# A change to a kernel

A Trainium2 kernel in raw Bass. Each change is traced through the code before it is run; then its result is given, and at the end why.

## The inputs

From the reference program:

~~~python
kernel_name = 'mk_metaformer_d1_conv_nhwc1024_r4_d81d26'
~~~

The reference program's inputs, by name, type and shape:

~~~text
x: float32 [1, 64, 32, 256]
L0_conv_pairs: float32 [1, 32, 32, 32]
L0_conv_ln_m_g: float32 [64]
L0_conv_ln_m_b: float32 [64]
L0_conv_ln_p_g: float32 [32]
L0_conv_ln_p_b: float32 [32]
L0_conv_Wq: float32 [64, 64]
L0_conv_Wk: float32 [64, 64]
L0_conv_Wv: float32 [64, 64]
L0_conv_Wg: float32 [64, 64]
L0_conv_bg: float32 [64]
L0_conv_Wb: float32 [32, 8]
L0_conv_Wo: float32 [64, 64]
L0_conv_bo: float32 [64]
L0_ffn_router_w: float32 [256, 8]
L0_ffn_router_b: float32 [8]
L0_ffn_gate_w: float32 [8, 256, 512]
L0_ffn_gate_b: float32 [8, 512]
L0_ffn_up_w: float32 [8, 256, 512]
L0_ffn_up_b: float32 [8, 512]
L0_ffn_down_w: float32 [8, 512, 256]
L0_ffn_down_b: float32 [8, 256]
~~~

## The kernel

This version passes the check below. Parts that the changes do not touch are left out, as marked.

~~~python
import concourse.bass as bass
from concourse import mybir
from contextlib import ExitStack
D_MODEL = 64
N_SEQ = 32
L_COL = 256
HEADS = 8
D_HEAD = D_MODEL // HEADS
P_DIM = 32
EXPERTS = 8
FF = 512
P = 128
N_HALF = N_SEQ // 2
QUADS = N_HALF // 4
L_HALF = L_COL // 2
GROUP = 4
CHUNK = 16
PAIR = 2 * CHUNK
PAIRS = L_COL // PAIR
TOK = CHUNK * N_SEQ
VCOL = D_HEAD + 1
Q_SCALE = float(D_HEAD) ** -0.5
TOKENS = D_MODEL * N_SEQ
TILES = TOKENS // P
TOP_K = 2
SLOTS = P
BLOCKS = (TOKENS * TOP_K + EXPERTS * (SLOTS - 1)) // SLOTS
BODY = (BLOCKS - 3) // 4
W_EXP = 2 * 2 * FF + (FF // P) * L_COL
# ... lines 30 to 32 left out
PIECE = ASSIGN // PIECES
EPS_COL = 1e-6
EPS_TOK = 1e-5
def build(nc, x, pairs, ln_m_g, ln_m_b, ln_p_g, ln_p_b, Wq, Wk, Wv, Wg, bg, Wb, Wo, bo,
          router_w, router_b, gate_w, gate_b, up_w, up_b, down_w, down_b, out):
    fp32, fp16, i32 = mybir.dt.float32, mybir.dt.float16, mybir.dt.int32
    ALU, ACT, AX = mybir.AluOpType, mybir.ActivationFunctionType, mybir.AxisListType
    ctx = ExitStack()
    with ctx:
        def sb(name, shape, dt=fp32):
            return ctx.enter_context(nc.sbuf_tensor(name, shape, dt))
        def sem(name):
            return ctx.enter_context(nc.semaphore(name))
        x_rows = sb("x_rows", [P, N_HALF, L_COL])
        z_stack = sb("z_stack", [P, L_COL, N_SEQ], fp16)
        w_exp = sb("w_exp", [P, EXPERTS * 2 * W_EXP], fp16)
        w_stage = sb("w_stage", [P, 3, W_PIECE])
        kq = sb("kq", [P, GROUP * TOK + 2 * TOK])
# ... lines 51 to 55 left out
        g_pre = sb("g_pre", [P, 2 * 4 * D_MODEL])
        att_n = sb("att_n", [P, 4, 2, D_MODEL])
# ... lines 58 to 62 left out
        ident_h = sb("ident_h", [P, P], fp16)
        ones_h = sb("ones_h", [P, P], fp16)
        w_hi = sb("w_hi", [P, 4 * D_MODEL], fp16)
        w_lo = sb("w_lo", [P, 4 * D_MODEL], fp16)
        bias_t = sb("bias_t", [64, 2 * P], fp16)
        pick = sb("pick", [64, P], fp16)
# ... lines 69 to 74 stand in the diff
        wo_half2 = sb("wo_half2", [P, 2, D_MODEL])
        center = gate[:, 1, 0:P]
# ... lines 77 to 84 stand in the diff
        q_sb = [kq[:, GROUP * TOK + TOK * i:GROUP * TOK + TOK * (i + 1)] for i in range(2)]
# ... lines 86 to 108 stand in the diff
        neg_mean = g_pre[:, 96:112]
# ... lines 110 to 119 stand in the diff
        minus_mean = gate[:, 1, P:2 * P]
        wo_half = g_pre[:, 128:192]
        z_flat = z_stack[:].rearrange("p l n -> p (l n)")
        z_stack_v = z_stack[:].rearrange("p (a l) (h n) -> p a l h n", a=2, h=2)
        xn = z_stack[:].rearrange("p l n -> p (l n)").bitcast(fp32).rearrange("p (n l) -> p n l", n=N_HALF)
# ... lines 125 to 184 left out
        def steps(eng, signal):
            count = [0]
            def step(ins):
                ins.then_inc(signal, 1)
                count[0] += 1
                eng.wait_ge(signal, count[0])
                return count[0]
# ... lines 192 to 200 stand in the diff
            rden_ready norm_ready gate_ready gate_one gated_ready x1_ready w_hi_done w_hi_pool w_lo_done
# ... lines 202 to 211 left out
        def _(sp):
# ... lines 213 to 225 left out
            def load_weights(e):
                parts = (gate_w[e].rearrange("(c p) i -> p c i", p=P), up_w[e].rearrange("(c p) i -> p c i", p=P),
                         down_w[e].rearrange("(c p) l -> p c l", p=P))
                for k in range(3):
                    if e >= 1:
                        if k < 2:
                            sp.wait_ge(s["w_hi_done"], 2 * (e - 1) + k + 1)
                        sp.wait_ge(s["w_lo_done"], 3 * (e - 1) + k + 1)
                    c = 2 if k < 2 else 4
# ... lines 235 to 248 stand in the diff
                if j >= 1 and j + 3 < PAIRS:
                    copy_tokens(j + 3)
                load_weights(j + 1)
            o_view = out[0:TOKENS, :].rearrange("(d h n) l -> h d n l", h=2, n=N_HALF)
            for part in range(2):
                sp.wait_ge(s["x1_ready"], 1 + PAIRS // 2 * (part + 1))
                cols = slice(L_HALF * part, L_HALF * (part + 1))
# ... lines 256 to 287 left out
        def _(pool):
            const = steps(pool, s["const_p"])
# ... lines 290 to 294 left out
            eye(ident_h[:])
            for h in range(2):
                rows = pick[32 * h:32 * h + 32, :].rearrange("p (u n) -> p u n", u=4)
                const(pool.memset(rows, 0.0))
                const(pool.affine_select(out=rows, in_=rows, compare_op=ALU.not_equal, fill=1.0, base=0,
# ... lines 300 to 311 stand in the diff
            for b in range(2):
                ones(pool.memset(v_t[:, b, :], 0.0))
# ... lines 314 to 324 stand in the diff
            def split_weights():
                prep(pool.tensor_tensor(w_lo[0:64, :], w_fold[0:64, :], w_hi[0:64, :], ALU.subtract))
# ... lines 327 to 344 stand in the diff
            def weights_low(e, pieces):
                for k in pieces:
                    pool.wait_ge(s["w_hi_done"], 2 * e + k + 1)
                    hi = w_exp[:, bass.ds(e * 2 * W_EXP + k * W_PIECE, W_PIECE)]
                    lo = w_exp[:, bass.ds(e * 2 * W_EXP + W_EXP + k * W_PIECE, W_PIECE)]
                    pool.tensor_tensor(lo, w_stage[:, k, :], hi, ALU.subtract).then_inc(s["w_lo_done"], 1)
# ... lines 351 to 440 left out
        def _(pe):
# ... lines 442 to 445 left out
            def fold_vectors():
                pe.wait_ge(s["par_in"], 16 * N_PAR)
# ... lines 448 to 452 left out
                for c in range(2):
# ... lines 454 to 514 stand in the diff
                for k, ready in ((0, "q_ps"), (1, "k_ps")):
                    for w, st in ((w_hi, True), (w_lo, False)):
                        for c in range(2):
                            mm = pe.matmul(bank[4 + k][64 * c:64 * c + 64, :], w[:, 64 * k:64 * k + 64],
                                           z[:, TOK * c:TOK * c + TOK], start=st, stop=not st)
                    mm.then_inc(s[ready], 1)
            def values(j, z):
                pe.wait_ge(s["q_ready"], j + 1)
                for t in range(8):
                    for w, st in ((w_hi, True), (w_lo, False)):
                        mm = pe.matmul(bank[4][:, D_MODEL * t:D_MODEL * t + D_MODEL],
                                       z[:, P * t:P * t + P], w[:, 128:192], start=st, stop=not st)
                mm.then_inc(s["v_ps"], 1)
            def gates(j, z):
                pe.wait_ge(s["k_ready"], GROUP * (j + 1))
                for w, st in ((w_hi, True), (w_lo, False)):
                    for c in range(2):
                        mm = pe.matmul(bank[5][64 * c:64 * c + 64, :], w[:, 192:256],
# ... lines 533 to 535 left out
            def scores(j, par, first=False):
                pe.wait_ge(s["k_ready"], GROUP * (j + 1))
                if not first:
                    pe.wait_ge(s["sub_ready"], 2 * j)
                for c in range(2):
                    for g in range(2):
                        pe.matmul(bank[2 * c + g], pick[:],
                                  bias_t[:, P * g:P * g + P].unsqueeze(1).broadcast_to([64, 4, P]),
                                  start=True, stop=False, skip_group_check=True)
                for q in range(4):
                    for u in range(4):
                        i = 4 * q + u
                        for c in range(2):
                            for g in range(2):
                                r0 = 64 * c + 32 * g
                                mm = pe.matmul(bank[2 * c + g][32 * u:32 * u + 32, P * q:P * q + P],
                                               q_sb[par][r0:r0 + 32, 32 * i:32 * i + 32],
                                               k_exp[r0:r0 + 32, :, 32 * i:32 * i + 32],
                                               start=False, stop=True, skip_group_check=True)
                mm.then_inc(s["s_ps"], 1)
# ... lines 556 to 575 left out
            def project_out(j):
                pe.wait_ge(s["gated_ready"], j + 1)
                turned = att_t[:].rearrange("p (u q h n) -> p h q u n", u=4, q=4, h=2)
                for c in range(2):
                    for h in range(2):
                        mm = pe.matmul(bank[7][64 * h:64 * h + 64, 256 * c:256 * c + 256], wo_half2[:, c, :],
                                       turned[:, h], start=True, stop=True)
                mm.then_inc(s["wo_ps"], 1)
            def pe_step(j, par, first=False):
# ... lines 585 to 593 left out
                attend(j, 0, par, first=first)
# ... lines 595 to 606 stand in the diff
                pe_step(2 * i + 2, 0)
            def router_tokens(c, k):
                if c == 1:
                    pe.wait_ge(s["rt_sb"], k + 1)
                for t in range(4):
                    mm = pe.transpose(bank[k][:, P * t:P * t + P], x_rows[:, 4 * k + t, P * c:P * c + P], ident[:])
                mm.then_inc(s["rt_ps"], 1)
            def router_logits(c, k):
                pe.wait_ge(s["rt_sb"], 4 * c + k + 1)
                mm = pe.matmul(bank[4][32 * k:32 * k + 32, :], rw_pad[:, c, :], x_t[c][k], start=(c == 0),
# ... lines 617 to 666 left out
            GU = [[bank[0], bank[1]], [bank[2], bank[3]]]
            XT, HT, YB = bank[4], bank[5], bank[6]
# ... lines 669 to 743 left out
            pe_block(2 * BODY, 1, more=1)
# ... lines 745 to 793 stand in the diff
                    act.wait_ge(s["ones_ready"], N_ONES)
                if j >= 2:
                    act.wait_ge(s["av_ps"], 2 * (j - 1))
                for u in range(GROUP):
                    rows = slice(32 * u, 32 * u + 32)
                    act.activation(v_tile[j % 2][rows, :, :, u, 0:D_HEAD],
                                   bank[4][rows, :].rearrange("p (t h c) -> p t h c", t=8, h=HEADS),
                                   ACT.Copy).then_inc(s["v_ready"], 1)
            def gate_tanh(j):
# ... lines 803 to 805 left out
                act.activation(gate[:, j % 2, :], bank[5], ACT.Tanh, bias=gb_col, scale=0.5)\
                    .then_inc(s["gate_ready"], 1)
            def queries_out(j):
                act.wait_ge(s["q_ps"], j + 1)
                if j >= 2:
                    act.wait_ge(s["s_ps"], j - 1)
                act.activation(q_sb[j % 2], bank[4], ACT.Identity, bias=qb_col, scale=Q_SCALE)\
                    .then_inc(s["q_ready"], 1)
            def keys_out(j):
                act.wait_ge(s["k_ps"], j + 1)
                if j >= 1:
                    act.wait_ge(s["s_ps"], j)
                for h in range(GROUP):
                    act.activation(k_exp[:, h, :], bank[5], ACT.Identity, bias=kb_head[:, h:h + 1],
                                   scale=head_mask[:, h:h + 1]).then_inc(s["k_ready"], 1)
            def exps(j, c):
                act.wait_ge(s["sub_ready"], 2 * j + c + 1)
                act.activation(s_exp[:, c, :, :], s_exp[:, c, :, :], ACT.Exp).then_inc(s["exp_ready"], 1)
            def weights_high(e, k):
                act.wait_ge(s[f"w_in{k}"], 16 * (e + 1))
                act.activation(w_exp[:, bass.ds(e * 2 * W_EXP + k * W_PIECE, W_PIECE)], w_stage[:, k, :],
                               ACT.Copy).then_inc(s["w_hi_done"], 1)
            def act_step(j):
# ... lines 829 to 836 left out
                if more:
# ... lines 838 to 845 stand in the diff
                act_step(j)
            def tokens_out(c, k):
                act.wait_ge(s["rt_ps"], 4 * c + k + 1)
                act.activation(x_t[c][k], bank[k][:], ACT.Copy).then_inc(s["rt_sb"], 1)
# ... lines 850 to 852 left out
            tokens_out(0, 3)
            def normalised(n):
                act.activation(xn[:, n, :], x_rows[:, n, :], ACT.Identity, bias=neg_mean[:, n:n + 1],
                               scale=rs_col[:, n:n + 1]).then_inc(s["xn_act"], 1)
            act.activation(sd_tok[:, 1:2], sd_tok[:, 0:1], ACT.Sqrt).then_inc(s["table_loaded"], 1)
            tokens_out(1, 0)
# ... lines 859 to 865 stand in the diff
            for n in range(TILES - 4):
                normalised(n)
            act.wait_ge(s["shift_ready"], 1)
            act.activation(r_exp, r_exp, ACT.Exp).then_inc(s["prob_ready"], 1)
            act.activation(sd_tok[:, 1:2], sd_tok[:, 0:1], ACT.Silu).then_inc(s["table_loaded"], 1)
            def tokens_high(b, par, first=False):
                act.wait_ge(s["xt_ps"], b + 1)
                if not first:
                    act.wait_ge(s["gu_ps"], 2 * (b - 1))
                act.activation(x_hi[par], bank[4][:, 0:L_COL].rearrange("p (c t) -> p c t", c=2),
                               ACT.Copy).then_inc(s["xh_ready"], 1)
# ... lines 877 to 907 left out
        def _(dve):
            step = steps(dve, s["dve_step"])
            n_v = [0]
# ... lines 911 to 923 stand in the diff
                    step(last)
# ... lines 925 to 934 stand in the diff
            step(dve.tensor_scalar(small_i[:, 1:2], small_i[:, 0:1], 3, 3, ALU.logical_shift_right, ALU.bitwise_and))
# ... lines 936 to 944 stand in the diff
                dve.wait_ge(s["stats_ready"], done + len(rows))
                for n in rows:
                    dve.bn_aggr(mv[:, n, :], bn[:, n, :]).then_inc(s["mean_ready"], 1)
            for q in range(QUADS):
# ... lines 949 to 1018 stand in the diff
                                  AX.X, ALU.max).then_inc(s["max_ready"], 1)
            def soften(j, c):
# ... lines 1021 to 1023 left out
                rows = "p g (a m) -> p (g a) m"
# ... lines 1025 to 1057 left out
            def dve_step(j):
# ... lines 1059 to 1068 left out
                soften(j, 1)
# ... lines 1070 to 1076 stand in the diff
            normalise(PAIRS - 1, 0)
# ... lines 1078 to 1080 left out
            dve.tensor_copy(rw_pad[:, :, 0:EXPERTS], rw_sb).then_inc(s["rw_ready"], 1)
# ... lines 1082 to 1086 left out
            for n in range(TILES // 2, TILES):
                dve.bn_stats(bn2[:, n, 0:6], x_rows[:, n, head]).then_inc(s["stats_ready"], 1)
            add_rows(PAIRS - 1)
            dve.wait_ge(s["x1_ready"], 1 + PAIRS)
            for n in range(TILES):
                dve.bn_stats(bn2[:, n, 6:12], x_rows[:, n, tail]).then_inc(s["stats_ready"], 1)
            dve.wait_ge(s["stats_ready"], 3 * TILES)
# ... lines 1094 to 1107 stand in the diff
            step(dve.tensor_scalar(spare_row, spare_row, float(TOKENS + 1), None, ALU.add))
            dve.wait_ge(s["lt_ps"], 1)
            all_experts = [P, TILES, EXPERTS]
            rev_b = rev_f.unsqueeze(1).broadcast_to(all_experts)
# ... lines 1112 to 1262 left out
~~~

## The check

Each version is built for the chip and then run in the instruction-level simulator with its race detector on. The run must end, and the outputs must be finite and agree with the reference within bounds. A version can fail by a data race, a semaphore race, a deadlock, NaN or inf, wrong values, a read of memory that it has not written, or a refusal by the build. The simulator fills memory that was never written with NaN and refuses most reads of bytes that still belong to an earlier tile.

## Change 1, to the kernel above

~~~diff
--- before.py
+++ after.py
@@ -69,6 +69,8 @@
         head_mask = sb("head_mask", [P, GROUP])
         kb_head = sb("kb_head", [P, GROUP])
         small = sb("small", [P, 218])
+        tok_s = sb("tok_s", [P, 2, 4, 32])
+        pair_c = sb("pair_c", [P, 64])
         small_i = sb("small_i", [P, 2], i32)
         maxes = sb("maxes", [P, 2, 2 * CHUNK])
         rden = sb("rden", [P, 2, 32])
@@ -77,8 +79,9 @@
         before = k_lo[:, 384:512]
         banks = ctx.enter_context(nc.psum_tensor("bank", [P, 8, 512], fp32))
         bank = [banks[:, i, :] for i in range(8)]
-        centred = [(bank[i], bank[i + 1]) for i in (0, 2, 6, 0)]
-        stacked = [(bank[i], bank[i + 1]) for i in (4, 4, 4, 6)]
+        order = (0, 2, 1, 3)
+        stages = [(h, q) for h in range(2) for q in order]
+        stacked = [bank[k] for k in range(QUADS)] + [bank[6 + k % 2] for k in range(QUADS)]
         et_flat = e_t[:].rearrange("p a b c -> p (a b c)")
         se_flat = s_exp[:].rearrange("p a b c -> p (a b c)")
         k_exp = kq[:, 0:GROUP * TOK].rearrange("p (h t) -> p h t", h=GROUP)
@@ -86,23 +89,28 @@
         z_pair = [z_two[:, i, :] for i in range(2)]
         qe_words = kq[:, 0:GROUP * TOK]
         ve_flat = v_flat[:, 0:3072]
-        spare = [w_exp[:, 2 * W_EXP * e:2 * W_EXP * (e + 1)].bitcast(fp32) for e in (EXPERTS - 2, EXPERTS - 1)]
-        z_words = spare[1][:, 0:2048]
-        par_flat = spare[1][:, 2048:]
+        spare = [w_exp[:, 2 * W_EXP * e:2 * W_EXP * (e + 1)].bitcast(fp32) for e in (EXPERTS - 3, EXPERTS - 2, EXPERTS - 1)]
+        z_words = spare[2][:, 0:2048]
+        par_flat = spare[2][:, 2048:]
         x_col = [t[:, 1024 * i:1024 * (i + 1)].rearrange("p (n l) -> p n l", n=4)
                  for t, i in ((et_flat, 0), (et_flat, 1), (z_words, 1))]
         x_col = [[t[:, n, :] for n in range(4)] for t in x_col]
         x_col.append([t[:, L_COL * n:L_COL * (n + 1)] for t in (gate[:, 0, :], att_t) for n in range(2)])
-        squares = [se_flat[:, 512 * h:512 * (h + 1)] for h in range(2)]
-        z_tok = [se_flat[:, 1024 + 512 * h:1024 + 512 * (h + 1)] for h in range(2)]
-        z_parts = [z_words.bitcast(fp16)[:, 1024 * h:1024 * (h + 1)].rearrange("p (t s d) -> p t s d", t=8, s=2) for h in range(2)]
+        squares = [se_flat[:, TOK * k:TOK * (k + 1)] for k in range(QUADS)]
+        z_tok = [kq[:, TOK * k:TOK * (k + 1)] for k in range(QUADS)]\
+            + [et_flat[:, TOK * k:TOK * (k + 1)] for k in range(QUADS)]
+        z_parts = [spare[0][:, TOK * k:TOK * (k + 1)] for k in range(6)]\
+            + [z_words[:, TOK * k:TOK * (k + 1)] for k in range(2)]
+        z_parts = [z.bitcast(fp16).rearrange("p (t s d) -> p t s d", t=8, s=2) for z in z_parts]
         w_raw = par_flat[:, 0:256]
         w_fold = par_flat[:, 256:512]
-        pair_g = par_flat[0:32, 512:544]
-        pair_b = par_flat[0:32, 544:576]
-        wb_sb = par_flat[0:32, 768:776]
-        pr = [spare[0][0:32, 1024 * i:1024 * (i + 1)].rearrange("p (i c) -> p i c", c=P_DIM) for i in range(3)]
-        pair_s = att_n[0:32].rearrange("p u c v -> p (u c v)")
+        pr = [spare[1][:, 256 * i:256 * (i + 1)].rearrange("p (i c) -> p i c", c=P_DIM) for i in range(2)]
+        pair_g, pair_b = pair_c[:, 0:1], pair_c[:, 1:2]
+        wb_sb = pair_c[:, 2:10]
+        pair_mv = pair_c[:, 16:32].rearrange("p (j s) -> p j s", s=2)
+        pair_sd, pair_r, pair_t = (pair_c[:, 32 + 8 * i:40 + 8 * i] for i in range(3))
+        eps_col, eps_tok = pair_c[:, 12:13], pair_c[:, 13:14]
+        bn_pair = g_pre[:, 320:368].rearrange("p (j s) -> p j s", s=6)
         bn = g_pre[:, 0:96].rearrange("p (n s) -> p n s", s=6)
         bn2 = g_pre[:, 128:320].rearrange("p (n s) -> p n s", s=12)
         mv = small[:, 0:32].rearrange("p (n s) -> p n s", s=2)
@@ -110,10 +118,10 @@
         g_col, b_col, bo_col, bg_col, qb_col, kb_col, vb_col, gb_col = (small[:, 144 + i:145 + i] for i in range(8))
         v_tile = [v_t[:, i, :].rearrange("p (t h b c) -> p t h b c", t=8, h=HEADS, b=GROUP) for i in range(2)]
         N_TABLES = 11
-        N_CONST, N_PAR, N_CENTER, N_ONES, N_PREP = 10, 18, 5, 2 + 2 * 4, 1 + 1 + 1 + 1 + 2
+        N_CONST, N_PAR, N_CENTER, N_ONES, N_PREP = 10, 18, 7, 2 + 2 * 4, 1 + 1 + 1 + 1 + 2
         var_col, sd_col, rs_col, tmp_col = (small[:, 32 + 16 * i:48 + 16 * i] for i in range(4))
-        sum_tok, var_tok, sd_tok = (small[:, 96 + 16 * i:112 + 16 * i] for i in range(3))
-        rs_tok, tmp_tok = (small[:, 160 + 16 * i:176 + 16 * i] for i in range(2))
+        sd_tok = small[:, 96:112]
+        sum_tok, sd_all, rs_tok, tmp_tok = ([tok_s[:, h, i, :] for h in range(2)] for i in range(4))
         rw_sb = small[:, 192:208].rearrange("p (c e) -> p c e", c=2)
         rb_row = small[:, 208:216]
         spare_row = small[:, 216:217]
@@ -192,9 +200,9 @@
             return step
         names = """
             const_p const_v z_in0 z_in1 dve_step x_in0 x_in1 x_in2 x_in3 par_in pairs_in pair_par_in r_in
-            w_in0 w_in1 w_in2 w_prep ones_ready pair_v pool_pair root_in root_out table_loaded
-            stats_ready mean_ready negm_ready xcol_dve xcol_act cen_ready sq_ready
-            ztok_ready zhi_ready zlo_ready zlo_last ztr_ready zst0 zst1 zst_last
+            w_in0 w_in1 w_in2 w_prep ones_ready pair_v pool_pair root_out table_loaded
+            stats_ready mean_ready negm_ready xcol_dve xcol_act cen_ready sq_ready sum_ready pair_stats
+            ztok_ready zhi_ready zlo_pool zlo_dve ztr_ready zst_act zst_dve
             pe_prep pe_bias vec_copied bias_copied
             q_ps k_ps v_ps g_ps s_ps av_ps at_ps wo_ps
             q_ready k_ready max_ready sub_ready exp_ready et_ready v_ready
@@ -235,14 +243,15 @@
                     sp.dma_start(w_stage[:, k, :].rearrange("p (c i) -> p c i", c=c),
                                  parts[k]).then_inc(s[f"w_in{k}"], 16)
             def copy_tokens(j):
+                if j == 4:
+                    sp.wait_ge(s["zst_dve"], 1 + QUADS)
                 if j >= 4:
                     sp.wait_ge(s["g_ps"], j - 1)
                 sp.dma_start(z_pair[j % 2], z_flat[:, PAIR * N_SEQ * j:PAIR * N_SEQ * (j + 1)])\
                     .then_inc(s[f"z_in{j % 2}"], 16)
             load_weights(0)
-            sp.wait_ge(s["zst_last"], 1)
-            sp.wait_ge(s["zst0"], QUADS)
-            sp.wait_ge(s["zst1"], QUADS - 1)
+            sp.wait_ge(s["zst_act"], QUADS - 1)
+            sp.wait_ge(s["zst_dve"], 1)
             copy_tokens(2)
             copy_tokens(3)
             for j in range(PAIRS - 1):
@@ -300,12 +309,11 @@
                                          pattern=[[0, 4], [-1, N_SEQ]], channel_multiplier=1))
             const(pool.memset(wo_half2[:], 0.0))
             const(pool.iota(small_i[:, 0:1], pattern=[[0, 1]], base=0, channel_multiplier=1))
-            mean_b = pair_s[:, 0:32].unsqueeze(2).broadcast_to([32, N_SEQ, P_DIM])
-            rstd_b = pair_s[:, 64:96].unsqueeze(2).broadcast_to([32, N_SEQ, P_DIM])
+            mean_b = pair_mv[:, :, 0:1].broadcast_to([P, 8, P_DIM])
+            rstd_b = pair_r.unsqueeze(2).broadcast_to([P, 8, P_DIM])
             pair = steps(pool, s["pool_pair"])
-            pool.wait_ge(s["pair_v"], 1)
+            pool.wait_ge(s["pair_stats"], 16)
             pair(pool.tensor_tensor(pr[0], pr[0], mean_b, ALU.subtract))
-            pair(pool.tensor_tensor(pr[1], pr[0], pr[0], ALU.mult))
             prep = steps(pool, s["w_prep"])
             prep(pool.memset(w_lo[64:128, :], 0.0))
             ones = steps(pool, s["ones_ready"])
@@ -314,11 +322,8 @@
             for t in v_tile:
                 for u in range(4):
                     ones(pool.memset(t[32 * u:32 * u + 32, :, :, u, D_HEAD], 1.0))
-            pool.wait_ge(s["pair_par_in"], 48)
-            pool.wait_ge(s["pair_v"], 2)
+            pool.wait_ge(s["pair_v"], 1)
             pair(pool.tensor_tensor(pr[0], pr[0], rstd_b, ALU.mult))
-            pair(pool.tensor_tensor(pr[0], pr[0], pair_g.unsqueeze(1).broadcast_to([32, N_SEQ, P_DIM]), ALU.mult))
-            pair(pool.tensor_tensor(pr[0], pr[0], pair_b.unsqueeze(1).broadcast_to([32, N_SEQ, P_DIM]), ALU.add))
             def prepare_weights():
                 pool.wait_ge(s["par_in"], 16 * N_PAR)
                 prep(pool.tensor_scalar(w_fold, w_raw, g_col, None, ALU.mult))
@@ -327,18 +332,13 @@
                 for b in range(2):
                     rows = slice(64 * b, 64 * b + 64)
                     prep(pool.tensor_scalar(wo_half2[rows, b, :], wo_half[rows, :], 0.5, None, ALU.mult))
-            for q in range(QUADS):
-                for h in range(2 if q < QUADS - 1 else 1):
-                    t = 2 * q + h
-                    pool.wait_ge(s["zhi_ready"], t + 1)
-                    pool.tensor_tensor(z_parts[h][:, :, 1, :], z_tok[h].rearrange("p (t d) -> p t d", t=8),
-                                       z_parts[h][:, :, 0, :], ALU.subtract).then_inc(s["zlo_ready"], 1)
-                if q == 0:
-                    prepare_weights()
-                if q == 1:
-                    prep(pool.tensor_copy(w_hi[:], w_fold))
-                if q == 2:
-                    split_weights()
+            prepare_weights()
+            prep(pool.tensor_copy(w_hi[:], w_fold))
+            split_weights()
+            for k in range(0, 2 * QUADS, 2):
+                pool.wait_ge(s["zhi_ready"], k + 1)
+                pool.tensor_tensor(z_parts[k][:, :, 1, :], z_tok[k].rearrange("p (t d) -> p t d", t=8),
+                                   z_parts[k][:, :, 0, :], ALU.subtract).then_inc(s["zlo_pool"], 1)
             def gate_plus_one(j):
                 pool.wait_ge(s["gate_ready"], j + 1)
                 pool.tensor_scalar(gate[:, j % 2, :], gate[:, j % 2, :], 1.0, None, ALU.add).then_inc(s["gate_one"], 1)
@@ -454,61 +454,51 @@
                     mm = pe.matmul(bank[7][:, 8:16], minus_mean, rw_sb[:, c, :], start=(c == 0), stop=(c == 1))
                 mm.then_inc(s["pe_prep"], 1)
             def pair_bias():
-                pe.wait_ge(s["pair_v"], 3)
-                out_v = bank[2][0:32, 0:HEADS * N_SEQ].rearrange("p (h i) -> p h i", i=N_SEQ)
+                pe.wait_ge(s["pair_v"], 2)
+                pe.wait_ge(s["pair_par_in"], 12 * 16)
                 for i in range(N_SEQ):
-                    mm = pe.matmul(out_v[:, :, i], pr[2][:, i, :], wb_sb, start=True, stop=True)
+                    rows = slice(32 * (i // 8), 32 * (i // 8) + 32)
+                    out_v = bank[6][rows, 0:64].rearrange("p (h i) -> p h i", i=8)
+                    mm = pe.matmul(out_v[:, :, i % 8], pr[1][rows, i % 8, :], wb_sb[rows, :], start=True, stop=True)
                 mm.then_inc(s["pe_bias"], 1)
-            def centre(q):
-                if q == 1:
-                    pe.wait_ge(s["xcol_act"], 4)
-                else:
-                    pe.wait_ge(s["xcol_dve"], 4 * max(q, 1))
-                if q == 0:
-                    pe.wait_ge(s["const_v"], N_CENTER)
-                for h in range(2):
+            def centre(k):
+                h, q = stages[k]
+                if k < QUADS:
+                    pe.wait_ge(s["xcol_act"] if q == 1 else s["xcol_dve"], {0: 4, 2: 8, 1: 4, 3: 10}[q])
                     if q == 3:
-                        pe.wait_ge(s["ztok_ready"], h + 1)
-                    for i in range(4):
-                        mm = pe.matmul(centred[q][h][:, P * i:P * i + P],
-                                       x_col[q][i][:, L_HALF * h:L_HALF * h + L_HALF], center,
-                                       start=True, stop=True)
-                    mm.then_inc(s["cen_ready"], 1)
-            def stack_tokens(q):
-                for h in range(2):
-                    if q == QUADS - 1 and h == 1:
-                        pe.wait_ge(s["zlo_last"], 1)
-                    else:
-                        pe.wait_ge(s["zlo_ready"], 2 * q + h + 1)
-                    if 1 <= q < QUADS - 1:
-                        pe.wait_ge(s[f"zst{h}"], q)
-                    dst = stacked[q][h][:].bitcast(fp16)
-                    for t in range(8):
-                        mm = pe.transpose(dst[:, P * t:P * t + P], z_parts[h][:, t, :, :].rearrange("p s d -> p (s d)"),
-                                          ident_h[:])
-                    mm.then_inc(s["ztr_ready"], 1)
+                        pe.wait_ge(s["xcol_act"], 6)
+                if k == QUADS + 2:
+                    pe.wait_ge(s["bias_copied"], 8)
+                if k == QUADS + 3:
+                    pe.wait_ge(s["vec_copied"], 1)
+                for i in range(4):
+                    mm = pe.matmul(bank[k][:, P * i:P * i + P], x_col[q][i][:, L_HALF * h:L_HALF * h + L_HALF],
+                                   center, start=True, stop=True)
+                mm.then_inc(s["cen_ready"], 1)
+            def stack_tokens(k):
+                pe.wait_ge(s["zlo_dve"] if k % 2 else s["zlo_pool"], k // 2 + 1)
+                if k >= QUADS + 2:
+                    pe.wait_ge(s["zst_dve"], k - QUADS)
+                dst = stacked[k].bitcast(fp16)
+                for t in range(8):
+                    mm = pe.transpose(dst[:, P * t:P * t + P], z_parts[k][:, t, :, :].rearrange("p s d -> p (s d)"),
+                                      ident_h[:])
+                mm.then_inc(s["ztr_ready"], 1)
             pe.wait_ge(s["const_p"], N_CONST)
             pe.wait_ge(s["const_v"], N_CENTER)
-            centre(0)
-            centre(1)
-            centre(2)
-            stack_tokens(0)
-            centre(3)
-            stack_tokens(1)
-            pe.wait_ge(s["ztok_ready"], 4)
             pair_bias()
-            pe.wait_ge(s["ztok_ready"], 6)
             fold_vectors()
-            stack_tokens(2)
-            stack_tokens(3)
+            for k in range(2 * QUADS):
+                centre(k)
+            for k in range(QUADS):
+                stack_tokens(k)
             def tokens_of(j, par):
                 return z_flat[:, PAIR * N_SEQ * j:PAIR * N_SEQ * (j + 1)] if isinstance(j, int) else z_pair[par]
             def project(j, z, first=False):
                 if first:
                     pe.wait_ge(s["w_prep"], N_PREP)
-                    pe.wait_ge(s["zst0"], QUADS)
-                    pe.wait_ge(s["zst1"], QUADS - 1)
-                    pe.wait_ge(s["zst_last"], 1)
+                    pe.wait_ge(s["zst_act"], QUADS - 1)
+                    pe.wait_ge(s["zst_dve"], 1)
                 else:
                     pe.wait_ge(s["v_ready"], GROUP * j)
                     pe.wait_ge(s["gate_ready"], j)
@@ -595,12 +585,13 @@
                 scores(j + 1, 1 - par)
                 gates(j + 1, z)
                 attend(j, 1, par)
-            pe.wait_ge(s["bias_copied"], 2)
             z = tokens_of(0, 0)
             project(0, z, first=True)
             values(0, z)
+            for k in range(QUADS, 2 * QUADS):
+                stack_tokens(k)
+            scores(0, 0, first=True)
             gates(0, z)
-            scores(0, 0, first=True)
             pe_step(0, 0, first=True)
             with pe.Fori(0, PAIRS // 2 - 1) as i:
                 pe_step(2 * i + 1, 1)
@@ -745,49 +736,50 @@
             pe_block(2 * BODY + 1, 0, more=0)
         @block.scalar
         def _(act):
-            act.dma_start(pr[0], pairs[0]).then_inc(s["pairs_in"], 16)
-            act.dma_start(pair_g, ln_p_g.partition_broadcast(32)).then_inc(s["pair_par_in"], 16)
-            act.dma_start(pair_b, ln_p_b.partition_broadcast(32)).then_inc(s["pair_par_in"], 16)
-            act.dma_start(wb_sb, Wb).then_inc(s["pair_par_in"], 16)
-            def root(k, dst, src):
-                act.wait_ge(s["root_in"], k + 1)
-                act.activation(dst, src, ACT.Sqrt).then_inc(s["root_out"], 1)
-            def stack_out(q, h):
-                act.wait_ge(s["ztr_ready"], 2 * q + h + 1)
+            for i in range(4):
+                rows = slice(32 * i, 32 * i + 32)
+                act.dma_start(pr[0][rows, :, :], pairs[0, :, 8 * i:8 * i + 8, :]).then_inc(s["pairs_in"], 16)
+            for i in range(4):
+                rows = slice(32 * i, 32 * i + 32)
+                act.dma_start(pair_g[rows, :], ln_p_g.rearrange("(c a) -> c a", a=1)).then_inc(s["pair_par_in"], 16)
+                act.dma_start(pair_b[rows, :], ln_p_b.rearrange("(c a) -> c a", a=1)).then_inc(s["pair_par_in"], 16)
+                act.dma_start(wb_sb[rows, :], Wb).then_inc(s["pair_par_in"], 16)
+            act.wait_ge(s["pair_stats"], 16)
+            act.wait_ge(s["const_v"], N_CENTER)
+            act.activation(pair_sd, pair_mv[:, :, 1], ACT.Sqrt, bias=eps_tok).then_inc(s["root_out"], 1)
+            act.wait_ge(s["mean_ready"], N_HALF)
+            act.activation(sd_col, mv[:, :, 1], ACT.Sqrt, bias=eps_col).then_inc(s["root_out"], 1)
+            act.wait_ge(s["negm_ready"], 1)
+            for n in (4, 5, 6, 7, 14, 15):
+                act.activation(x_col[n // 4][n % 4], x_rows[:, n, :], ACT.Identity, bias=neg_mean[:, n:n + 1],
+                               scale=rs_col[:, n:n + 1]).then_inc(s["xcol_act"], 1)
+            def squared(k):
+                act.wait_ge(s["cen_ready"], k + 1)
+                if k >= QUADS:
+                    act.wait_ge(s["sum_ready"], k - QUADS + 1)
+                act.activation(squares[k % QUADS], bank[k], ACT.Square, scale=1.0 / 8).then_inc(s["sq_ready"], 1)
+            def token_roots(h):
+                act.wait_ge(s["sum_ready"], QUADS * (h + 1))
+                act.activation(sd_all[h], sum_tok[h], ACT.Sqrt, bias=eps_tok).then_inc(s["root_out"], 1)
+            def high_parts(k):
+                act.wait_ge(s["ztok_ready"], k + 1)
+                act.activation(z_parts[k][:, :, 0, :], z_tok[k].rearrange("p (t d) -> p t d", t=8),
+                               ACT.Copy).then_inc(s["zhi_ready"], 1)
+            def stack_out(k):
+                h, q = stages[k]
+                act.wait_ge(s["ztr_ready"], k + 1)
                 act.activation(z_stack_v[:, h, :, :, 4 * q:4 * q + 4],
-                               stacked[q][h][:].bitcast(fp16).rearrange("p (i h l) -> p l h i", i=4, h=2),
-                               ACT.Copy).then_inc(s[f"zst{h}"], 1)
-            root(0, pair_s[:, 96:128], pair_s[:, 32:64])
-            root(1, sd_col, var_col)
-            act.wait_ge(s["negm_ready"], 1)
-            for i in range(4):
-                n = 4 + i
-                act.activation(x_col[1][i], x_rows[:, n, :], ACT.Identity, bias=neg_mean[:, n:n + 1],
-                               scale=rs_col[:, n:n + 1]).then_inc(s["xcol_act"], 1)
-            def squared(q):
-                for h in range(2):
-                    act.wait_ge(s["cen_ready"], 2 * q + h + 1)
-                    if q >= 1:
-                        act.wait_ge(s["root_in"], q + 2)
-                    act.activation(squares[h], centred[q][h][:], ACT.Square).then_inc(s["sq_ready"], 1)
-            squared(0)
-            for q in range(QUADS):
-                root(q + 2, sd_tok, var_tok)
-                if q + 1 < QUADS:
-                    squared(q + 1)
-                if 1 <= q < QUADS - 1:
-                    stack_out(q - 1, 1)
-                for h in range(2):
-                    act.wait_ge(s["ztok_ready"], 2 * q + h + 1)
-                    if q >= 1:
-                        act.wait_ge(s["ztr_ready"], 2 * (q - 1) + h + 1)
-                    act.activation(z_parts[h][:, :, 0, :], z_tok[h].rearrange("p (t d) -> p t d", t=8),
-                                   ACT.Copy).then_inc(s["zhi_ready"], 1)
-                if q == QUADS - 1:
-                    stack_out(q - 1, 1)
-                if q >= 1:
-                    stack_out(q - 1, 0)
-            stack_out(QUADS - 1, 0)
+                               stacked[k].bitcast(fp16).rearrange("p (i h l) -> p l h i", i=4, h=2),
+                               ACT.Copy).then_inc(s["zst_act"], 1)
+            for k in range(QUADS):
+                squared(k)
+            token_roots(0)
+            for k in range(QUADS, 2 * QUADS):
+                squared(k)
+            for k in range(QUADS):
+                high_parts(k)
+            for k in range(QUADS - 1):
+                stack_out(k)
             def values_out(j):
                 act.wait_ge(s["v_ps"], j + 1)
                 if j == 0:
@@ -838,8 +830,11 @@
                     values_out(j + 1)
                     gate_tanh(j + 1)
                 weights_high(j, 1)
+            token_roots(1)
             queries_out(0)
             keys_out(0)
+            for k in range(QUADS, 2 * QUADS):
+                high_parts(k)
             values_out(0)
             gate_tanh(0)
             for j in range(PAIRS):
@@ -859,7 +854,8 @@
             tokens_out(1, 1)
             tokens_out(1, 2)
             tokens_out(1, 3)
-            root(6, sd_col, var_col)
+            act.wait_ge(s["mean_ready"], 2 * TILES)
+            act.activation(sd_col, mv[:, :, 1], ACT.Sqrt, bias=eps_tok).then_inc(s["root_out"], 1)
             act.wait_ge(s["logit_ps"], 1)
             act.activation(logit_t, bank[4][:], ACT.Copy).then_inc(s["lt_ready"], 1)
             act.wait_ge(s["rs_ready"], 1)
@@ -911,13 +907,12 @@
             def const(ins):
                 ins.then_inc(s["const_v"], 1)
                 n_v[0] += 1
-            def rsqrt(k, y, v, sd, t, ready):
+            def rsqrt(k, y, v, eps, sd, t, ready):
                 dve.wait_ge(s["root_out"], k + 1)
                 step(dve.reciprocal(y, sd))
-                step(dve.tensor_tensor(t, v, y, ALU.mult))
-                step(dve.tensor_tensor(t, t, y, ALU.mult))
-                step(dve.tensor_scalar(t, t, -0.5, 1.5, ALU.mult, ALU.add))
-                last = dve.tensor_tensor(y, y, t, ALU.mult)
+                step(dve.scalar_tensor_tensor(out=t, in0=v, scalar=eps, in1=y, op0=ALU.add, op1=ALU.mult))
+                step(dve.scalar_tensor_tensor(out=t, in0=t, scalar=-0.5, in1=y, op0=ALU.mult, op1=ALU.mult))
+                last = dve.scalar_tensor_tensor(out=y, in0=t, scalar=1.5, in1=y, op0=ALU.add, op1=ALU.mult)
                 if ready:
                     last.then_inc(ready, 1)
                 else:
@@ -925,10 +920,12 @@
             const(dve.memset(ones_h[:], 1.0))
             step(dve.memset(minus_mean, -1.0 / L_COL))
             const(dve.memset(center, 0.0))
-            dve.wait_ge(s["const_v"], 2)
+            const(dve.memset(eps_col, EPS_COL))
+            const(dve.memset(eps_tok, EPS_TOK))
+            dve.wait_ge(s["const_v"], 4)
             for h in range(2):
                 const(dve.memset(center[64 * h:64 * h + 64, 64 * h:64 * h + 64], -1.0 / D_MODEL))
-            dve.wait_ge(s["const_v"], 4)
+            dve.wait_ge(s["const_v"], 6)
             dve.wait_ge(s["const_p"], N_CONST)
             const(dve.tensor_tensor(center, center, ident[:], ALU.add))
             assert n_v[0] == N_CENTER
@@ -936,9 +933,12 @@
             step(dve.tensor_copy(small[:, 150:151], small_i[:, 1:2]))
             for h in range(GROUP):
                 step(dve.tensor_scalar(head_mask[:, h:h + 1], small[:, 150:151], float(h), None, ALU.is_equal))
-            dve.wait_ge(s["pairs_in"], 16)
-            step(dve.tensor_reduce(pair_s[:, 0:32], pr[0], AX.X, ALU.add))
-            dve.tensor_scalar(pair_s[:, 0:32], pair_s[:, 0:32], 1.0 / P_DIM, None, ALU.mult).then_inc(s["pair_v"], 1)
+            dve.wait_ge(s["pairs_in"], 64)
+            for i in range(8):
+                dve.bn_stats(bn_pair[:, i, :], pr[0][:, i, :]).then_inc(s["pair_stats"], 1)
+            dve.wait_ge(s["pair_stats"], 8)
+            for i in range(8):
+                dve.bn_aggr(pair_mv[:, i, :], bn_pair[:, i, :]).then_inc(s["pair_stats"], 1)
             def statistics(rows, done):
                 for n in rows:
                     dve.bn_stats(bn[:, n, :], x_rows[:, n, :]).then_inc(s["stats_ready"], 1)
@@ -949,70 +949,74 @@
                 dve.wait_ge(s[f"x_in{q}"], 32)
                 statistics(range(4 * q, 4 * q + 4), 4 * q)
                 if q == 1:
-                    dve.wait_ge(s["pool_pair"], 2)
-                    step(dve.tensor_reduce(pair_s[:, 32:64], pr[1], AX.X, ALU.add))
-                    dve.tensor_scalar(pair_s[:, 32:64], pair_s[:, 32:64], 1.0 / P_DIM, EPS_TOK, ALU.mult, ALU.add)\
-                        .then_inc(s["root_in"], 1)
-                    dve.wait_ge(s["root_in"], 1)
-                if q == 2:
-                    rsqrt(0, pair_s[:, 64:96], pair_s[:, 32:64], pair_s[:, 96:128], pair_s[:, 128:160], s["pair_v"])
-            dve.wait_ge(s["mean_ready"], N_HALF)
-            dve.tensor_scalar(var_col, mv[:, :, 1], EPS_COL, None, ALU.add).then_inc(s["root_in"], 1)
-            dve.wait_ge(s["root_in"], 2)
-            rsqrt(1, rs_col, var_col, sd_col, tmp_col, None)
+                    rsqrt(0, pair_r, pair_mv[:, :, 1], EPS_TOK, pair_sd, pair_t, s["pair_v"])
+            dve.wait_ge(s["pool_pair"], 2)
+            step(dve.transpose(pr[1].rearrange("p i c -> p (i c)"), pr[0].rearrange("p i c -> p (i c)")))
+            dve.wait_ge(s["pair_par_in"], 12 * 16)
+            dve.tensor_scalar(pr[1], pr[1], pair_g, pair_b, ALU.mult, ALU.add).then_inc(s["pair_v"], 1)
+            rsqrt(1, rs_col, mv[:, :, 1], EPS_COL, sd_col, tmp_col, None)
             dve.scalar_tensor_tensor(out=neg_mean, in0=mv[:, :, 0], scalar=-1.0, in1=rs_col, op0=ALU.mult,
                                      op1=ALU.mult).then_inc(s["negm_ready"], 1)
-            def columns(q):
-                for i in range(4):
+            def columns(q, count=4):
+                for i in range(count):
                     n = 4 * q + i
                     dve.tensor_scalar(x_col[q][i], x_rows[:, n, :], mv[:, n, 0:1], rs_col[:, n:n + 1],
                                       ALU.subtract, ALU.mult).then_inc(s["xcol_dve"], 1)
             columns(0)
             columns(2)
-            columns(3)
-            for q in range(QUADS):
-                for h in range(2):
-                    dve.wait_ge(s["sq_ready"], 2 * q + h + 1)
-                    step(dve.tensor_reduce(sum_tok[:, 8 * h:8 * h + 8], squares[h].rearrange("p (t d) -> p t d", t=8),
-                                           AX.X, ALU.add))
-                dve.tensor_scalar(var_tok, sum_tok, 1.0 / D_MODEL, EPS_TOK, ALU.mult, ALU.add)\
-                    .then_inc(s["root_in"], 1)
-                dve.wait_ge(s["root_in"], q + 3)
-                rsqrt(q + 2, rs_tok, var_tok, sd_tok, tmp_tok, None)
-                for h in range(2):
-                    if q >= 1:
-                        dve.wait_ge(s["zlo_ready"], 2 * (q - 1) + h + 1)
-                    r = rs_tok[:, 8 * h:8 * h + 8].unsqueeze(2).broadcast_to([P, 8, D_MODEL])
-                    dve.tensor_tensor(z_tok[h].rearrange("p (t d) -> p t d", t=8),
-                                      centred[q][h][:].rearrange("p (t d) -> p t d", t=8), r,
+            columns(3, 2)
+            dve.wait_ge(s["pe_bias"], 1)
+            bias_v = [bias_t[32 * i:32 * i + 32, :].rearrange("p (h i) -> p h i", i=N_SEQ) for i in range(2)]
+            for i in range(4):
+                rows, cols = slice(32 * i, 32 * i + 32), slice(8 * i, 8 * i + 8)
+                dve.tensor_copy(bias_v[0][:, :, cols], bank[6][rows, 0:64].rearrange("p (h i) -> p h i", i=8))\
+                    .then_inc(s["bias_copied"], 1)
+            dve.wait_ge(s["bias_copied"], 4)
+            for i in range(4):
+                rows, cols = slice(32 * i, 32 * i + 32), slice(8 * i, 8 * i + 8)
+                dve.tensor_tensor(bias_v[1][:, :, cols], bank[6][rows, 0:64].rearrange("p (h i) -> p h i", i=8),
+                                  bias_v[0][:, :, cols], ALU.subtract).then_inc(s["bias_copied"], 1)
+            dve.wait_ge(s["pe_prep"], 1)
+            step(dve.tensor_scalar(qb_col, bank[7][:, 0:1], Q_SCALE, None, ALU.mult))
+            step(dve.tensor_copy(kb_col, bank[7][:, 1:2]))
+            step(dve.tensor_scalar(kb_head[:], head_mask[:], kb_col, None, ALU.mult))
+            step(dve.tensor_copy(vb_col, bank[7][:, 2:3]))
+            step(dve.tensor_scalar(gb_col, bank[7][:, 3:4], bg_col, 0.5, ALU.add, ALU.mult))
+            dve.tensor_tensor(rw_sb, rw_sb, bank[7][:, 8:16].unsqueeze(1).broadcast_to([P, 2, EXPERTS]),
+                              ALU.add).then_inc(s["vec_copied"], 1)
+            def token_sums(h):
+                for k in range(QUADS * h, QUADS * (h + 1)):
+                    dve.wait_ge(s["sq_ready"], k + 1)
+                    dve.tensor_reduce(sum_tok[h][:, 8 * (k % QUADS):8 * (k % QUADS) + 8],
+                                      squares[k % QUADS].rearrange("p (t d) -> p t d", t=8),
+                                      AX.X, ALU.add).then_inc(s["sum_ready"], 1)
+            def token_norms(h):
+                dve.wait_ge(s["sum_ready"], QUADS * (h + 1))
+                rsqrt(2 + h, rs_tok[h], sum_tok[h], EPS_TOK, sd_all[h], tmp_tok[h], None)
+                for k in range(QUADS * h, QUADS * (h + 1)):
+                    r = rs_tok[h][:, 8 * (k % QUADS):8 * (k % QUADS) + 8].unsqueeze(2).broadcast_to([P, 8, D_MODEL])
+                    dve.tensor_tensor(z_tok[k].rearrange("p (t d) -> p t d", t=8),
+                                      bank[k].rearrange("p (t d) -> p t d", t=8), r,
                                       ALU.mult).then_inc(s["ztok_ready"], 1)
-                if q == 0:
-                    dve.wait_ge(s["pool_pair"], 5)
-                    dve.transpose(pr[2].rearrange("p i c -> p (i c)"), pr[0].rearrange("p i c -> p (i c)"))\
-                        .then_inc(s["pair_v"], 1)
-                if q == 3:
-                    dve.wait_ge(s["pe_prep"], 1)
-                    step(dve.tensor_scalar(qb_col, bank[7][:, 0:1], Q_SCALE, None, ALU.mult))
-                    step(dve.tensor_copy(kb_col, bank[7][:, 1:2]))
-                    step(dve.tensor_scalar(kb_head[:], head_mask[:], kb_col, None, ALU.mult))
-                    step(dve.tensor_copy(vb_col, bank[7][:, 2:3]))
-                    step(dve.tensor_scalar(gb_col, bank[7][:, 3:4], bg_col, 0.5, ALU.add, ALU.mult))
-                    dve.tensor_tensor(rw_sb, rw_sb, bank[7][:, 8:16].unsqueeze(1).broadcast_to([P, 2, EXPERTS]),
-                                      ALU.add).then_inc(s["vec_copied"], 1)
-                    dve.wait_ge(s["vec_copied"], 1)
-            dve.wait_ge(s["zhi_ready"], 2 * QUADS)
-            dve.tensor_tensor(z_parts[1][:, :, 1, :], z_tok[1].rearrange("p (t d) -> p t d", t=8),
-                              z_parts[1][:, :, 0, :], ALU.subtract).then_inc(s["zlo_last"], 1)
-            dve.wait_ge(s["pe_bias"], 1)
-            dve.tensor_copy(bias_t[0:32, :], bank[2][0:32, 0:256]).then_inc(s["bias_copied"], 1)
-            dve.wait_ge(s["bias_copied"], 1)
-            dve.tensor_tensor(bias_t[32:64, :], bank[2][0:32, 0:256], bias_t[0:32, :], ALU.subtract)\
-                .then_inc(s["bias_copied"], 1)
-            def last_tokens():
-                dve.wait_ge(s["ztr_ready"], 2 * QUADS)
-                dve.tensor_copy(z_stack_v[:, 1, :, :, 4 * (QUADS - 1):],
-                                stacked[QUADS - 1][1][:].bitcast(fp16).rearrange("p (i h l) -> p l h i", i=4, h=2))\
-                    .then_inc(s["zst_last"], 1)
+            def low_part(k):
+                dve.wait_ge(s["zhi_ready"], k + 1)
+                dve.tensor_tensor(z_parts[k][:, :, 1, :], z_tok[k].rearrange("p (t d) -> p t d", t=8),
+                                  z_parts[k][:, :, 0, :], ALU.subtract).then_inc(s["zlo_dve"], 1)
+            def stack_out(k):
+                h, q = stages[k]
+                dve.wait_ge(s["ztr_ready"], k + 1)
+                dve.tensor_copy(z_stack_v[:, h, :, :, 4 * q:4 * q + 4],
+                                stacked[k].bitcast(fp16).rearrange("p (i h l) -> p l h i", i=4, h=2))\
+                    .then_inc(s["zst_dve"], 1)
+            token_sums(0)
+            token_norms(0)
+            low_part(1)
+            low_part(3)
+            token_sums(1)
+            stack_out(3)
+            token_norms(1)
+            low_part(5)
+            low_part(7)
             def row_maxes(j, c):
                 dve.wait_ge(s["s_ps"], j + 1)
                 dve.tensor_reduce(maxes[:, c, :], banks[:, 2 * c:2 * c + 2, :].rearrange("p g (a m) -> p (g a) m", m=N_SEQ),
@@ -1070,7 +1074,8 @@
                 if j >= 1:
                     add_rows(j - 1)
                 turn(j, 1)
-            last_tokens()
+            for k in range(QUADS, 2 * QUADS):
+                stack_out(k)
             dve.sem_inc(s["x1_ready"], 1)
             for j in range(PAIRS):
                 dve_step(j)
@@ -1094,14 +1099,12 @@
             for n in range(TILES):
                 dve.bn_aggr(mv[:, n, :], bn2[:, n, :]).then_inc(s["mean_ready"], 1)
             dve.wait_ge(s["mean_ready"], 2 * TILES)
-            dve.tensor_scalar(var_col, mv[:, :, 1], EPS_TOK, None, ALU.add).then_inc(s["root_in"], 1)
-            dve.wait_ge(s["root_in"], 7)
             dve.wait_ge(s["route_p"], N_TABLES)
             step(dve.tensor_copy(iota_f, r_iota128))
             step(dve.tensor_copy(thr_f, r_thr))
             step(dve.tensor_copy(tid_f, r_tid))
             step(dve.tensor_copy(rev_f, r_rev))
-            rsqrt(6, rs_col, var_col, sd_col, tmp_col, None)
+            rsqrt(4, rs_col, mv[:, :, 1], EPS_TOK, sd_col, tmp_col, None)
             dve.scalar_tensor_tensor(out=neg_mean, in0=mv[:, :, 0], scalar=-1.0, in1=rs_col,
                                      op0=ALU.mult, op1=ALU.mult).then_inc(s["rs_ready"], 1)
             step(dve.tensor_copy(spare_row, small_i[:, 0:1]))
~~~

### Trace

1. Hunks in order.
- New SBUF `tok_s` and `pair_c`, about 1.25 KiB per partition.
- `centred` goes. `order`, `stages` and an eight-entry `stacked` arrive: banks 0 to 3, then 6, 7, 6, 7.
- `spare` gains a third expert slot. `squares`, `z_tok`, `z_parts`, `pr` and the pair constants are re-homed.
- `N_CENTER` becomes 7. The token statistics are split per half.
- The semaphore list changes: `root_in`, `zlo_ready`, `zlo_last`, `zst0/1` and `zst_last` go; `sum_ready`, `pair_stats`, `zst_act`, `zst_dve`, `zlo_pool` and `zlo_dve` come.
- SP: new waits before `copy_tokens`.
- Pool: pair normalisation on 128 partitions; low parts of even k.
- PE: `pair_bias` to bank 6, `centre(k)` to `bank[k]`, new `stack_tokens(k)`, new first-use waits in `project`, late stacking of k = 4..7.
- ACT: pair DMAs, roots with bias, squares, high parts, `stack_out`, `token_roots(1)` placed late.
- DVE: three-step `rsqrt`, eps memsets, pair statistics, bias copies, sums, norms, low parts and stacking.

2. Constants. `const` on DVE runs for `ones_h`, `center`, `eps_col` and `eps_tok` (4), then two blocks (6), then the add of `ident` (7). The waits are 4 and 6, and `N_CENTER` is 7. ACT waits `const_v` 7 before using `eps_tok`. The count closes.

3. Pair path. DVE waits `pairs_in` 64, which is four DMAs of 16. Eight `bn_stats` give `pair_stats` 8, and eight `bn_aggr` give 16. Pool subtracts the mean at 16 (`pool_pair` 1). ACT's root gives `root_out` 1, and `rsqrt(0)` gives `pair_v` 1. Pool multiplies (`pool_pair` 2). DVE transposes at 2 with a step, waits 192 on `pair_par_in`, and scales (`pair_v` 2). PE waits for 2 and for 192. No cycle appears, and gamma and beta per partition match the channel-major layout after 32x32 block transposes.

4. Bias and vectors in PSUM. `pair_bias` writes bank 6 in four quadrants, with row tile i and column tile i. The row tiles share a bank but lie in different quadrants, and the Trainium skill's PSUM page places the collision per bank and quadrant. DVE copies eight times, and `centre(6)` waits `bias_copied` 8. `fold_vectors` uses bank 7, and `centre(7)` waits `vec_copied` 1. These two closings hold.

5. Centring. Stages are k=0..3: q = 0, 2, 1, 3 at h=0; k=4..7: the same q at h=1. Waits: q=0 `xcol_dve` 4; q=2 8; q=1 `xcol_act` 4; q=3 `xcol_dve` 10 and `xcol_act` 6. Increments are 4+4+2 on DVE and 6 on ACT. After stage 3 all columns exist, so h=1 needs no more waits. Banks 0..7 all hold centred tokens.

6. Roots. `root_out` receives pair 1, columns 2, `token_roots(0)` 3, `token_roots(1)` 4, last 5. `rsqrt` waits k+1 with k = 0, 1, 2, 3, 4. The ACT `Square` with scale 1/8 gives x²/64, so the sum is the mean square. The three-step formula gives t=(v+eps)·y, then -0.5·t·y, then (t+1.5)·y. Correct.

7. `squares` reuse. `squared(4)` waits `sum_ready` 1, `squared(7)` waits 4; DVE's `token_sums(0)` supplies them without needing the second half. `low_part(3)` waits `zhi_ready` 4, which ACT gives after `squared(7)`. No deadlock is seen.

8. First half stacking. `stack_tokens(0)` waits `zlo_pool` 1, which implies the high part, which implies `ztok_ready` 1, which DVE posts after reading bank 0. ACT's square of bank 0 came before `sum_ready`. k=3 goes through `zlo_dve` 2 likewise. Overwriting banks 0..3 is ordered.

9. Does anything hold `project(0, z, first=True)` until banks 4 and 5 are free? The matmuls write `bank[4 + k][64 * c:64 * c + 64, :]`, so banks 4 and 5. The first-use waits are `w_prep` N_PREP, `zst_act` QUADS - 1 = 3 and `zst_dve` 1. Banks 4 and 5 hold centred tokens of k=4 and k=5, whose last reader is `token_norms(1)` through `bank[k].rearrange(...)`.

10. DVE order is `token_sums(1)`, `stack_out(3)` (making `zst_dve` 1), then `token_norms(1)`. So value 1 arrives before the reads of banks 4 and 5. ACT order is `stack_out(0..2)` (making `zst_act` 3), then `token_roots(1)`, which makes `root_out` 4. `token_norms(1)` starts with `dve.wait_ge(s["root_out"], 4)`. Hence both stack counts are complete before DVE may even begin the rsqrt of the second half.

11. Could `w_prep` hold PE back? Pool does `prepare_weights`, the `w_hi` copy and `split_weights` before its low parts, and PE's `stack_tokens(0)` already depends on `zlo_pool` 1. The six prep increments therefore precede that. It gives no order with `token_norms(1)`. The loop over `bank[4 + k]` follows the `if first` block directly, with no further wait.

12. Concrete run: `stack_out(2)` and `stack_out(3)` finish, PE passes and writes q projections with `start=True` into bank 4, and k into bank 5. Meanwhile ACT runs `token_roots(1)` and DVE runs four small steps before reading bank 4. The PE write and the DVE read of bank 4 have no semaphore path in either direction: `queries_out(0)` waits for `q_ps`, yet DVE waits only on `root_out` 4, posted earlier on ACT.

13. Bank 6 has a second gap. `stack_tokens(4)` writes bank 6 after `zlo_pool` 3, which needs `zhi_ready` 5, so `ztok_ready` 5. The read of bank 6 by `token_norms(1)` at k=6 posts `ztok_ready` 7. `values(0, z)` before it waits only `q_ready` 1, which follows `token_roots(1)`. So that read is also uncovered. `stack_tokens(5)` on bank 7 needs `zlo_dve` 3, from `low_part(5)`, issued after all norms; it is covered.

14. Remaining places. `stack_tokens(6)` and `(7)` wait `zst_dve` 2 and 3, given by `stack_out(4)` and `(5)`; ordered. `copy_tokens(4)` waits `zst_dve` 5, the full count. The SBUF growth is small.

15. Weighing: nothing found stops the build or deadlocks earlier. The missing order on banks 4 and 5 is present on every schedule and the second gap on bank 6 adds to it. The overwritten values would also be wrong, but the race detector should report the unordered PSUM accesses first. The forecast is a data race.

Verdict before the run: it fails with a data race (chance of passing: 4 in 100).

### Result

The version failed with a data race.

~~~text
PsumBankConflict: PSUM bank conflict (core 0): DVE READ(bank) and the earlier Activation READ(bank) both use PSUM bank 4, partitions 0-31, and nothing orders them: the earlier instruction is Activation instruction #42 and engine DVE is only synchronized with Activation instructions through #41.
Prior Instruction I-3654 : ACT Activation wait:S[q_ps]>=1 out=[dt.float32@kq_set+2048:[[3072, 128], [1, 512]]] in=[dt.float32@bank_set+2048:[[4096, 128], [1, 512]], dt.float32@small_set+148:[[218, 128], [1, 1]], 0.3535533905932738, 0] func=ActivationFunctionType.Identity  update:S[q_ready]++1
Current Instruction I-4508 : DVE TensorTensor wait:S[dve_step]>=28 out=[dt.float32@e_t_set:[[2048, 128], [1, 512]]] in=[dt.float32@bank_set+2048:[[4096, 128], [1, 512]], dt.float32@tok_s_set+192:[[256, 128], [1, 8], [0, 64]]] op=AluOpType.mult  update:S[ztok_ready]++1
~~~

## Trying a fix

Steps 9 to 13 found it: bank 4's ACT read is `queries_out(0)` (`q_ps` >= 1), the DVE read `token_norms(1)` (`dve_step` >= 28). PE needs `ztok_ready` 6 before `project`, 7 before `stack_tokens(4)`. Separately, re-homed `sd_tok` has no printed writer but feeds ACT's table loads; initialise it.

~~~diff
--- before.py
+++ after.py
@@ -478,4 +478,6 @@
             def stack_tokens(k):
                 pe.wait_ge(s["zlo_dve"] if k % 2 else s["zlo_pool"], k // 2 + 1)
+                if k == QUADS:
+                    pe.wait_ge(s["ztok_ready"], QUADS + 3)
                 if k >= QUADS + 2:
                     pe.wait_ge(s["zst_dve"], k - QUADS)
@@ -498,4 +500,5 @@
                 if first:
                     pe.wait_ge(s["w_prep"], N_PREP)
+                    pe.wait_ge(s["ztok_ready"], QUADS + 2)
                     pe.wait_ge(s["zst_act"], QUADS - 1)
                     pe.wait_ge(s["zst_dve"], 1)
@@ -920,4 +923,5 @@
             const(dve.memset(ones_h[:], 1.0))
             step(dve.memset(minus_mean, -1.0 / L_COL))
+            step(dve.memset(sd_tok, 1.0))
             const(dve.memset(center, 0.0))
             const(dve.memset(eps_col, EPS_COL))
~~~

Counts 6 and 7 follow the DVE reads of bank 5 and bank 6. They depend only on centring, squares and `token_roots(1)`, none of which waits for `project`, so no cycle appears. The memset precedes `const_v` 7, which ACT awaits, and `step` counts itself. No space is added. The remaining risk is an alias in left-out lines or a later fault that the conflict hid; a pass is more likely. Chance of passing: 77 in 100.

The patched version passed the check.

The run confirms the three hunks together (not run on a chip). The two waits cure the fault and give up the overlap of the first projection with the second half's norms up to k=5. The memset was never tested alone, and a left-out line may write `sd_tok`, so its need is unproven. "They depend only on centring, squares and `token_roots(1)`" is false: `low_part(3)` and `stack_out(3)` precede `token_norms(1)` on DVE. Still no cycle.

## Why change 1 failed

Two engines may not use one bank and quadrant without order, two reads included: so the message and the Trainium skill's PSUM page. Before the change banks 4 and 5 held only stacked tokens, and `project` waited for every stack count. A chip could give wrong results: the page reports a hardware error and mostly wrong data when such reads overlap in time, and PE could overwrite tokens that DVE still needs.

The trace in hindsight. The forecast was right, and steps 9 to 12 decided it. The second gap of step 13, bank 6 at k=6, is real by the code though not reported; the patched version closes it with `ztok_ready` `QUADS + 3` in `stack_tokens`.

The trace missed one thing: the change drops `root(q + 2, sd_tok, var_tok)`, yet `act.activation(sd_tok[:, 1:2], sd_tok[:, 0:1], ACT.Sqrt)` stays, and no printed line of the failing version writes `sd_tok` before it. That is likely a read of unwritten memory, but no run shows it, since the memset came in the same patch as the waits. Step 10 errs in one detail: `token_norms(1)` first waits for `sum_ready` 8, and the wait for `root_out` 4 comes after it, in `rsqrt`. The conclusion of the step does not depend on this.

To carry over. When a change keeps data live in PSUM banks longer, check that the first later user of each bank waits for its last reader on every engine, not merely for an earlier stage, and treat two engines' reads of one bank and quadrant as needing order too.
